# A change to a kernel

A Trainium2 kernel in raw Bass for eight cores. Each change is traced through the code before it is run; then its result is given, and at the end why.

## The inputs

From the reference program:

~~~python
kernel_name = 'mk_recurrent_d1_jaxref_2048_9d3a5e'
def setup_inputs(seed: int = 0):
    np.random.seed(seed)
    _w = jnp.asarray
    def _L0_attn_setup():
        import jax, jax.numpy as jnp
        import numpy as np
        D_HEAD = 64
        WINDOW = 64
        ROPE_BASE = 10000.0
        def _rope(x):
            L, d = (x.shape[-2], x.shape[-1])
            half = d // 2
            inv_freq = 1.0 / ROPE_BASE ** (jnp.arange(half, dtype=jnp.float32) / half)
            ang = jnp.arange(L, dtype=jnp.float32)[:, None] * inv_freq
            cos, sin = (jnp.cos(ang), jnp.sin(ang))
            x1, x2 = (x[..., :half], x[..., half:])
            return jnp.concatenate([x1 * cos - x2 * sin, x1 * sin + x2 * cos], axis=-1)
        key = jax.random.key(seed)
        ks = jax.random.split(key, 4)
        B, L, D, H = (4, 2048, 2048, 2048)
        nh = H // D_HEAD
        S = 16
        u = jax.random.normal(ks[0], (B, L, D), jnp.float32)
        Wqkv = jax.random.normal(ks[1], (3 * H, D), jnp.float32) / np.sqrt(D)
        bqkv = jnp.zeros((3 * H,), jnp.float32)
        Wo = jax.random.normal(ks[2], (D, H), jnp.float32) / np.sqrt(H)
        bo = jnp.zeros((D,), jnp.float32)
        sinks = jax.random.normal(ks[3], (nh, S, D_HEAD), jnp.float32) / np.sqrt(D_HEAD)
        return {'u': u, 'Wqkv': Wqkv, 'bqkv': bqkv, 'Wo': Wo, 'bo': bo, 'sinks': sinks}
    _L0_attn_in = _L0_attn_setup()
    def _L0_ffn_setup():
        import jax, jax.numpy as jnp
        import numpy as np
        HIDDEN = 2048
        INTER = 8192
        BATCH, LOCAL_SEQ = (2, 4096)
        key = jax.random.key(seed)
        k1, k2, k3 = jax.random.split(key, 3)
        h_shard = jax.random.normal(k1, (BATCH, LOCAL_SEQ, HIDDEN), dtype=jnp.float32)
        w_gate_up = jax.random.normal(k2, (2 * INTER, HIDDEN), dtype=jnp.float32) * 0.02
        w_down = jax.random.normal(k3, (HIDDEN, INTER), dtype=jnp.float32) * 0.02
        return {'h_shard': h_shard, 'w_gate_up': w_gate_up, 'w_down': w_down}
    _L0_ffn_in = _L0_ffn_setup()
    _d = {
        "L0_attn_u": _L0_attn_in["u"],
        "L0_attn_Wqkv": _L0_attn_in["Wqkv"],
        "L0_attn_bqkv": _L0_attn_in["bqkv"],
        "L0_attn_Wo": _L0_attn_in["Wo"],
        "L0_attn_bo": _L0_attn_in["bo"],
        "L0_attn_sinks": _L0_attn_in["sinks"],
        "L0_ffn_w_gate_up": _L0_ffn_in["w_gate_up"],
        "L0_ffn_w_down": _L0_ffn_in["w_down"],
    }
    _x0 = _d["L0_attn_u"]
    _d["L0_attn_u"] = jax.random.normal(jax.random.fold_in(jax.random.key(seed), 1), (2, 4096, 2048), dtype=_x0.dtype)
    del _x0
    return _d
~~~

## The kernel

This version passes the check below. Parts that the changes do not touch are left out, as marked.

~~~python
import numpy as np
from contextlib import ExitStack
import concourse.bass as bass
import concourse.mybir as mybir
from concourse.bass_utils import run_bass_kernel_spmd
F32 = mybir.dt.float32
BF16 = mybir.dt.bfloat16
AF = mybir.ActivationFunctionType
OP = mybir.AluOpType
B, L, D = 2, 4096, 2048
NCORE = 8
TOK = 1024
HALO = 64
EXT = TOK + 2 * HALO
NT = EXT // 128
DH, NH, NS = 64, 32, 16
NG = 8
NCH = 64
NEG = -1.0e30
BIG = 3.0e38
SW = 272
NSLOT_RING = 6
LO_CH = 26
CHUNKS = [1, 3, 3, 3, 3, 3, 3, 3, 4, 38]
NPT = 128
LAG = 4
def chunk_base(st):
    return sum(CHUNKS[:st])
def stage_units(st):
    out = []
    ch = list(range(chunk_base(st), chunk_base(st + 1)))
    def chunk():
        if ch:
            c = ch.pop(0)
            out.extend([("g", c, 0), ("g", c, 1), ("u", c, 0), ("u", c, 1)])
    if st == 0:
        for tt in range(NT):
            out.extend([("v", 0, tt), ("v", 1, tt)])
    if st < NG:
        out.extend([("q", st, i) for i in range(4)])
        chunk()
        out.extend([("k", st, i) for i in range(6)])
        chunk()
        if st >= 2:
            out.extend([("v", st, tt) for tt in range(NT)])
    while ch:
        chunk()
    return out
WEIGHT = {"q": 8, "k": 6, "v": 4, "g": 8, "u": 8}
NST = len(CHUNKS)
def steps_of(st):
    if st < 1 or st > NG:
        return 0, 0
    return 16 * (st - 1), 16 * st + (LAG if st == NG else 0)
def steps_after(st, k):
    lo, hi = steps_of(st)
    us = stage_units(st)
    tot = sum(WEIGHT[u[0]] for u in us)
    before = sum(WEIGHT[u[0]] for u in us[:k])
    upto = before + WEIGHT[us[k][0]]
    return range(lo + before * (hi - lo) // tot, lo + upto * (hi - lo) // tot)
def unit_table():
    idx = {}
    for st in range(NST):
        for u in stage_units(st):
            idx[u] = len(idx)
    return idx
UNIT = unit_table()
NU = len(UNIT)
def slot_list():
    slots, end = [], []
    for st in range(NST):
        for kind, x, i in stage_units(st):
            if kind == "v" and i == 0:
                for part in range(2):
                    slots.append(("v", x, part))
                    end.append(UNIT[("v", x, NT - 1)] + 1)
            elif kind == "q" and i % 2 == 0:
                slots.append(("q", x, i // 2))
                end.append(UNIT[("q", x, i + 1)] + 1)
            elif kind == "k" and i % 3 == 0:
                slots.append(("k", x, i // 3))
                end.append(UNIT[("k", x, i + 2)] + 1)
            elif kind in ("g", "u") and i == 0:
                slots.append((kind, x, 0))
                end.append(UNIT[(kind, x, 1)] + 1)
# ... lines 87 to 93 left out
SLOTS, SLOT_END = slot_list()
SLOT = {s: i for i, s in enumerate(SLOTS)}
NSLOT = len(SLOTS)
Q_RANGE = [(0, 512), (512, 512)]
K_RANGE = [(0, 384), (384, 384), (768, 384)]
def build_program():
    nc = bass.Bass("TRN2", target_bir_lowering=False)
    def din(name, shape):
        return nc.dram_tensor(name, shape, F32, kind="ExternalInput").ap()
# ... lines 103 to 109 left out
    d_snk_n = din("sinks_n", [32, 16 * 128])
    d_cos = din("cos_t", [128, EXT])
    d_sin = din("sin_t", [128, EXT])
    d_msk = din("masks", [128, 3 * 288])
    d_id = din("ident", [128, 128])
    d_out = nc.dram_tensor("out_t", [16, 128, TOK], F32, kind="ExternalOutput").ap()
    d_o = nc.dram_tensor("o_scr", [16, 128, TOK], BF16, kind="Internal").ap()
    base = (nc.sbuf_base + 63) // 64 * 64
    top = [base]
    def sb(name, shape, dt, at=None):
        per = int(np.prod(shape[1:])) * (4 if dt == F32 else 2)
        off = top[0] if at is None else at[0]
        t = nc.alloc_sbuf_tensor_at(name, shape, dt, offset=off)
        (top if at is None else at)[0] = off + (per + 31) // 32 * 32
        return t
# ... lines 125 to 138 left out
    hg_at = top[0]
# ... lines 140 to 147 left out
    def hid(c):
        return h_lo[:, c, :] if c < LO_CH else h_hi[:, c - LO_CH, :]
    at = [lo_at]
# ... lines 151 to 153 left out
    at = [hi_at]
    q_pad = [sb(f"q_pad{i}", [128, 2, 2, TOK], BF16, at) for i in range(2)]
    k_c = [sb(f"k_c{i}", [128, 2, EXT], BF16, at) for i in range(2)]
    v_p = [sb(f"v_p{i}", [128, NT, 2, 192], BF16, at) for i in range(2)]
    x1s = sb("x1s", [128, EXT], F32, at)
# ... lines 159 to 161 left out
    xr = [sb(f"xr{i}", [128, 2, 512], BF16, at) for i in range(2)]
    cos_t = sb("cos_sb", [128, EXT], F32, at)
    sin_t = sb("sin_sb", [128, EXT], F32, at)
    sm = [sb(f"sm{i}", [128, 2 * SW], F32, at) for i in range(2)]
    p_bf = [sb(f"p{i}", [128, 2 * SW], BF16, at) for i in range(3)]
    pt_sb = [sb(f"pt{i}", [128, 640], BF16, at) for i in range(2)]
    o_buf = [sb(f"o_buf{i}", [128, TOK], BF16, at) for i in range(2)]
    vb = [sb(f"vb{i}", [128, 256], F32, at) for i in range(2)]
    snk_n = sb("snk_n", [128, 16 * 128], BF16, at)
    snk_t = sb("snk_t", [128, 16 * NS], BF16, at)
    msk = sb("msk", [128, 3 * 288], F32, at)
    att_end = at[0]
    assert att_end <= nc.sbuf_usable_end, (att_end, nc.sbuf_usable_end)
    at = [xn_at]
# ... lines 176 to 178 left out
    at = [hg_at]
    ob = [sb(f"ob{i + 2}", [128, 512], F32, at) for i in range(2)] + ob_x
    at = [rest_at]
    ut = [sb(f"ut{i}", [128, 512], F32, at) for i in range(4)]
    assert at[0] <= nc.sbuf_usable_end
    with ExitStack() as es:
        eg = es.enter_context
        def ps(name, shape, dt):
            return eg(nc.psum_tensor(name, shape, dt))
        bank = [ps(f"bank{i}", [128, 512], F32) for i in range(4)]
        with ExitStack() as ln:
            ps_tr = [ln.enter_context(nc.psum_tensor(f"ps_tr{i}", [128, 8, 128], BF16))
                     for i in range(4)]
        ps_a = ps("ps_a", [128, 512], F32)
        ps_b = ps("ps_b", [128, 512], F32)
        ps_t = ps("ps_t", [128, 1024], BF16)
        ps_o = ps("ps_o", [128, 512], F32)
        def sem(name):
            return eg(nc.semaphore(name))
# ... lines 198 to 208 left out
        s_free = [sem(f"s_free{i}") for i in range(4)]
        s_tab = sem("s_tab")
        s_vb = [sem(f"s_vb{i}") for i in range(2)]
        s_snk = sem("s_snk")
        s_z = sem("s_z")
        s_rope = sem("s_rope")
        s_rel = [sem(f"s_rel{i}") for i in range(2)]
        s_tg = sem("s_tg")
        s_sc = sem("s_sc")
        s_mx = sem("s_mx")
        s_ex = sem("s_ex")
        s_nm = sem("s_nm")
        s_tp = sem("s_tp")
        s_pt = sem("s_pt")
        s_av = sem("s_av")
        s_oe = sem("s_oe")
        s_os = [sem(f"s_os{i}") for i in range(2)]
# ... lines 226 to 232 left out
        def n_ranges(r, p):
            return (r + 2 - p) // 2
        @block.sync
        def _(s):
# ... lines 237 to 239 left out
            s.dma_start(out=vb[0][:], in_=d_vb[0:1, :].broadcast_to([128, 256])).then_inc(s_vb[0], 16)
            s.dma_start(out=vb[1][:], in_=d_vb[1:2, :].broadcast_to([128, 256])).then_inc(s_vb[1], 16)
            for tt in range(4, NT):
                s.wait_ge(s_xn, tt - 3)
                s.dma_start(out=u_tok[tt % 4][:],
                            in_=d_u[tt * 128:(tt + 1) * 128, :]).then_inc(s_u[tt % 4], 16)
            s.dma_start(out=b_qk[:], in_=d_bqk).then_inc(s_tab, 16)
            s.dma_start(out=cos_t[:], in_=d_cos).then_inc(s_tab, 16)
            s.dma_start(out=sin_t[:], in_=d_sin).then_inc(s_tab, 16)
            s.dma_start(out=msk[:], in_=d_msk).then_inc(s_tab, 16)
            s.dma_start(out=bo_pc[:], in_=d_bo).then_inc(s_tab, 16)
            s.wait_ge(s_z, 5)
            for g in range(NG):
                if g >= 2:
                    s.wait_ge(s_sc, 16 * (g - 1))
                for i in range(5):
                    r = 5 * g + i
                    s.wait_ge(s_rope, r + 1)
                    off, ln = Q_RANGE[i] if i < 2 else K_RANGE[i - 2]
                    for x in range(2):
                        for h in range(4):
                            row = 64 * (h % 2) + 32 * x
                            if i < 2:
                                dst = q_pad[g % 2][row:row + 32, h // 2, h % 2, off:off + ln]
                            else:
                                dst = k_c[g % 2][row:row + 32, h // 2, off:off + ln]
                            s.dma_start(out=dst, in_=xr[r % 2][32 * h:32 * h + 32, x, 0:ln]
                                        ).then_inc(s_rel[r % 2], 16)
                if g >= 1 and g + 1 < NG:
                    gn = g + 1
                    n = UNIT[("v", gn - 2, NT - 1)]
                    s.wait_ge(s_free[n % 4], n // 4 + 1)
                    s.dma_start(out=vb[gn % 2][:], in_=d_vb[gn:gn + 1, :].broadcast_to([128, 256])
                                ).then_inc(s_vb[gn % 2], 16)
# ... lines 274 to 292 left out
        def _(g):
# ... lines 294 to 296 left out
            g.memset(v_p[0][:], 0.0).then_inc(s_z, 1)
            g.memset(v_p[1][:], 0.0).then_inc(s_z, 1)
            g.memset(q_pad[0][:], 0.0).then_inc(s_z, 1)
            g.memset(q_pad[1][:], 0.0).then_inc(s_z, 1)
            g.memset(snk_n[:], 0.0).then_inc(s_z, 1)
            g.wait_ge(s_z, 5)
            g.dma_start(out=snk_n[0:32, :], in_=d_snk_n).then_inc(s_snk, 16)
            g.dma_start(out=snk_t[:], in_=d_snk_t).then_inc(s_snk, 16)
            for i in range(NSLOT_RING, NSLOT):
                g.wait_ge(s_mm, SLOT_END[i - NSLOT_RING])
# ... lines 307 to 309 left out
        def _(t):
            t.wait_ge(s_id, 16)
            def weights(kind, x, part):
                i = SLOT[(kind, x, part)]
                t.wait_ge(s_w[i % NSLOT_RING], 16 * (i // NSLOT_RING + 1))
                return ring[i % NSLOT_RING]
            def held(kind, x, part):
                return ring[SLOT[(kind, x, part)] % NSLOT_RING]
            def bank_of(n):
                if n >= 4:
                    t.wait_ge(s_free[n % 4], n // 4)
                return bank[n % 4]
            def values(x, tt):
                wa, wb = (weights if tt == 0 else held)("v", x, 0), (weights if tt == 0 else held)("v", x, 1)
                p = bank_of(UNIT[("v", x, tt)])
                for kc in range(16):
                    w = wa if kc < 8 else wb
                    ins = t.matmul(p[:, 0:256], xn[:, kc, tt * 128:(tt + 1) * 128],
                                   w[:, (kc % 8) * 256:(kc % 8 + 1) * 256],
                                   start=(kc == 0), stop=(kc == 15))
                ins.then_inc(s_mm, 1)
            def project(w, p, lo, ln):
                for kc in range(16):
                    ins = t.matmul(p[:, 0:ln], w[:, kc * 128:(kc + 1) * 128],
                                   xn[:, kc, lo:lo + ln], start=(kc == 0), stop=(kc == 15))
                ins.then_inc(s_mm, 1)
            def scores(j):
                g, pp, qt = j // 16, j // 8 % 2, j % 8
                c = j // 8
                if j % 16 == 0:
                    for p in range(2):
                        t.wait_ge(s_rel[p], 128 * n_ranges(5 * g + 4, p))
                if j >= 1:
                    t.wait_ge(s_mx, j)
                q = [q_pad[g % 2][:, pp, hh, qt * 128:(qt + 1) * 128] for hh in range(2)]
                keys = k_c[g % 2][:, pp, qt * 128:qt * 128 + 256]
                snk = snk_t[:, c * NS:(c + 1) * NS]
                t.matmul(ps_a[:, 0:256], q[0], keys, start=True, stop=True)
                t.matmul(ps_a[:, 256:272], q[0], snk, start=True, stop=True)
                t.matmul(ps_b[:, 16:272], q[1], keys, start=True, stop=True)
                t.matmul(ps_b[:, 0:16], q[1], snk, start=True, stop=True).then_inc(s_sc, 1)
            def transposes(j):
                t.wait_ge(s_nm, j + 1)
                if j >= 1:
                    t.wait_ge(s_pt, j)
                p = p_bf[j % 3]
                for n, col in enumerate((0, 128, 256, 288, 416)):
                    ins = t.transpose(ps_t[:, n * 128:(n + 1) * 128], p[:, col:col + 128], id_bf[:])
                ins.then_inc(s_tp, 1)
            def weighted(j):
                g, pp, qt = j // 16, j // 8 % 2, j % 8
                c = j // 8
                if j % 16 == 0:
                    n = UNIT[("v", g, NT - 1)]
                    t.wait_ge(s_free[n % 4], n // 4 + 1)
                t.wait_ge(s_pt, j + 1)
                if j >= 1:
                    t.wait_ge(s_oe, j)
                pt, v = pt_sb[j % 2], v_p[g % 2]
                o = ps_o[:, 0:128]
                t.matmul(o, v[:, qt, pp, 0:128], pt[:, 0:128], start=True, stop=False)
                t.matmul(o, v[:, qt + 1, pp, 0:128], pt[:, 128:256], start=False, stop=False)
                t.matmul(o, snk_n[:, c * 128:(c + 1) * 128], pt[:, 256:384], start=False, stop=False)
                t.matmul(o, v[:, qt, pp, 64:192], pt[:, 384:512], start=False, stop=False)
                t.matmul(o, v[:, qt + 1, pp, 64:192], pt[:, 512:640], start=False,
                         stop=True).then_inc(s_av, 1)
            for st in range(NST):
                for k, (kind, x, i) in enumerate(stage_units(st)):
# ... lines 378 to 404 left out
                    for j in steps_after(st, k):
                        if j == 0:
                            t.wait_ge(s_snk, 32)
                            t.wait_ge(s_z, 5)
                        if j < NPT:
# ... lines 410 to 414 left out
            for i in range(2):
                n = UNIT[("u", NCH - 1, i)]
                t.wait_ge(s_free[n % 4], n // 4 + 1)
            for oc in range(16):
                n = NU + 4 * oc
# ... lines 420 to 439 left out
        def _(v):
            def statistics(tt):
                v.wait_ge(s_u[tt % 4], 16 * (tt // 4 + 1))
                if tt >= 2:
                    v.wait_ge(s_xn, tt - 1)
                for n in range(4):
                    v.bn_stats(stats[tt % 2][:, n, :], u_tok[tt % 4][:, n * 512:(n + 1) * 512])
                v.drain()
                v.bn_aggr(mv[tt % 2][:], stats[tt % 2][:].rearrange("p a b -> p (a b)"))
                v.drain()
                v.tensor_scalar_add(var[tt % 2][:], mv[tt % 2][:, 1:2], 1e-5).then_inc(s_var, 1)
            def reciprocal_deviation(tt):
                v.wait_ge(s_sq, tt + 1)
                v.reciprocal(rstd[tt % 2][:], sq[tt % 2][:])
                v.drain()
                v.tensor_scalar(nmr[tt % 2][:], mv[tt % 2][:, 0:1], rstd[tt % 2][:], -1.0,
                                OP.mult, OP.mult).then_inc(s_st, 1)
            def first_half(tt):
                v.wait_ge(s_tr, 2 * tt + 1)
                v.tensor_copy(xn[:, 0:8, tt * 128:(tt + 1) * 128],
                              ps_tr[(2 * tt) % 4][:]).then_inc(s_x0, 1)
            def evict_values(x, tt):
                n = UNIT[("v", x, tt)]
                v.wait_ge(s_mm, n + 1)
                if tt == 0:
                    if x < 2:
                        v.wait_ge(s_z, x + 1)
                    v.wait_ge(s_vb[x % 2], 16 * (x // 2 + 1))
                    if x >= 2:
                        v.wait_ge(s_av, 16 * (x - 1))
                dst = v_p[x % 2][:, tt, :, :].rearrange("p a (b c) -> p a b c", b=3)[:, :, 0:3:2, :]
                v.tensor_tensor(dst,
                                bank[n % 4][:, 0:256].rearrange("p (a b c) -> p a b c", a=2, b=2),
                                vb[x % 2][:].rearrange("p (a b c) -> p a b c", a=2, b=2),
                                OP.add).then_inc(s_free[n % 4], 1)
            def rotate(kind, x, i):
                parts = 2 if kind == "q" else 3
                off, ln = (Q_RANGE if kind == "q" else K_RANGE)[i % parts]
                lo = off + HALO if kind == "q" else off
                r = 5 * x + (i % parts) + (0 if kind == "q" else 2)
                n, n1 = UNIT[(kind, x, i)], UNIT[(kind, x, i - parts)]
                col = 4 * x + (1 if kind == "q" else 3)
                cs, sn, x1 = cos_t[:, lo:lo + ln], sin_t[:, lo:lo + ln], x1s[:, off:off + ln]
                p, b2 = bank[n % 4][:, 0:ln], b_qk[:, col:col + 1]
                v.wait_ge(s_mm, n + 1)
                v.drain()
                v.scalar_tensor_tensor(tB[:, 0:ln], p, b2, sn, OP.add, OP.mult)
                v.scalar_tensor_tensor(tC[:, 0:ln], p, b2, cs, OP.add, OP.mult).then_inc(s_free[n % 4], 1)
                v.wait_ge(s_free[n1 % 4], n1 // 4 + 1)
                v.tensor_tensor(tA[:, 0:ln], x1, cs, OP.mult)
                v.tensor_tensor(x1, x1, sn, OP.mult)
                if r >= 2:
                    v.wait_ge(s_rel[r % 2], 128 * (r // 2))
                v.drain()
                v.tensor_tensor(xr[r % 2][:, 0, 0:ln], tA[:, 0:ln], tB[:, 0:ln], OP.subtract)
                v.tensor_tensor(xr[r % 2][:, 1, 0:ln], x1, tC[:, 0:ln], OP.add).then_inc(s_rope, 1)
            def gate(x, i):
                n = UNIT[("g", x, i)]
                v.wait_ge(s_tg, 2 * x + i + 1)
                v.scalar_tensor_tensor(hg[i][:], tg[i][:], 1.0, bank[n % 4][:],
                                       OP.add, OP.mult).then_inc(s_free[n % 4], 1)
            def hidden(x, i, silu):
# ... lines 502 to 511 left out
                else:
                    v.drain()
                    v.scalar_tensor_tensor(dst, hg[i][:], 0.5, bank[n % 4][:],
                                           OP.mult, OP.mult).then_inc(s_free[n % 4], 1)
            def maxima(j):
                v.wait_ge(s_sc, j + 1)
                if j >= 2:
                    v.wait_ge(s_ex, j - 1)
                qt = j % 8
                mo = 288 * (0 if qt == 0 else (2 if qt == 7 else 1))
                v.tensor_tensor_reduce(sm[j % 2][:, 0:SW], ps_a[:, 0:SW], msk[:, mo + 16:mo + 288],
                                       -0.125, BIG, OP.add, OP.min, n2[j % 2][:, 0:1])
                v.tensor_tensor_reduce(sm[j % 2][:, SW:2 * SW], ps_b[:, 0:SW], msk[:, mo:mo + SW],
                                       -0.125, BIG, OP.add, OP.min, n2[j % 2][:, 1:2]).then_inc(s_mx, 1)
            def normalise(j):
                v.wait_ge(s_ex, j + 1)
                v.reciprocal(rc[j % 2][:], rs[j % 3][:])
                v.drain()
                p = p_bf[j % 3]
                v.tensor_scalar_mul(p[:, 0:SW], p[:, 0:SW], rc[j % 2][:, 0:1])
                v.tensor_scalar_mul(p[:, SW:2 * SW], p[:, SW:2 * SW], rc[j % 2][:, 1:2]).then_inc(s_nm, 1)
            def evict_transposes(j):
                v.wait_ge(s_tp, j + 1)
                if j >= 2:
                    v.wait_ge(s_av, j - 1)
                v.tensor_copy(pt_sb[j % 2][:], ps_t[:, 0:640]).then_inc(s_pt, 1)
# ... lines 538 to 550 left out
            for st in range(NST):
                for k, (kind, x, i) in enumerate(stage_units(st)):
# ... lines 553 to 560 left out
                    for j in steps_after(st, k):
# ... lines 562 to 565 left out
                        if 3 <= j < NPT + 3:
                            evict_transposes(j - 3)
            for m in range(32):
# ... lines 569 to 574 left out
                v.scalar_tensor_tensor(ob[m % 4][:], bank[n % 4][:], bo_pc[:, oc:oc + 1], tg[hf][:],
                                       OP.add, OP.mult).then_inc(s_free[n % 4], 1)
                v.wait_ge(s_ut[m % 4], 16 * (m // 4 + 1))
                v.drain()
                v.tensor_tensor(ob[m % 4][:], ob[m % 4][:], ut[m % 4][:], OP.add).then_inc(s_ob, 1)
        @block.scalar
        def _(sc):
            def deviation(tt):
                sc.wait_ge(s_var, tt + 1)
                sc.activation(sq[tt % 2][:], var[tt % 2][:], AF.Sqrt).then_inc(s_sq, 1)
            def normal(tt):
                sc.wait_ge(s_st, tt + 1)
                if tt >= 2:
                    sc.wait_ge(s_tr, 2 * (tt - 1))
                sc.activation(xn_tok[tt % 2][:], u_tok[tt % 4][:], AF.Identity,
                              bias=nmr[tt % 2][:], scale=rstd[tt % 2][:]).then_inc(s_xn, 1)
            def second_half(tt):
                sc.wait_ge(s_tr, 2 * tt + 2)
                sc.activation(xn[:, 8:16, tt * 128:(tt + 1) * 128], ps_tr[(2 * tt + 1) % 4][:],
                              AF.Copy).then_inc(s_x1, 1)
            def first_features(kind, x, i):
                parts = 2 if kind == "q" else 3
                off, ln = (Q_RANGE if kind == "q" else K_RANGE)[i]
                n = UNIT[(kind, x, i)]
                col = 4 * x + (0 if kind == "q" else 2)
                sc.wait_ge(s_mm, n + 1)
                if i == 0 and (x or kind == "k"):
                    sc.wait_ge(s_rope, 5 * x + (0 if kind == "q" else 2))
                sc.activation(x1s[:, off:off + ln], bank[n % 4][:, 0:ln], AF.Identity,
                              bias=b_qk[:, col:col + 1]).then_inc(s_free[n % 4], 1)
            def gate(x, i, silu):
                n = UNIT[("g", x, i)]
                sc.wait_ge(s_mm, n + 1)
                if x >= 1:
                    m = UNIT[("u", x - 1, i)]
                    sc.wait_ge(s_free[m % 4], m // 4 + 1)
                if silu:
                    sc.activation(tg[i][:], bank[n % 4][:], AF.Silu).then_inc(s_free[n % 4], 1)
                else:
                    sc.activation(tg[i][:], bank[n % 4][:], AF.Tanh, scale=0.5).then_inc(s_tg, 1)
            def exponentials(j):
                sc.wait_ge(s_mx, j + 1)
                if j >= 3:
                    sc.wait_ge(s_tp, j - 2)
                for hh in range(2):
                    cols = slice(hh * SW, (hh + 1) * SW)
                    ins = sc.activation(p_bf[j % 3][:, cols], sm[j % 2][:, cols], AF.Exp,
                                        bias=n2[j % 2][:, hh:hh + 1], scale=-1.0,
                                        accum_out=rs[j % 3][:, hh:hh + 1])
                ins.then_inc(s_ex, 1)
            def evict_weighted(j):
                c, qt = j // 8, j % 8
                sc.wait_ge(s_av, j + 1)
                if qt == 0 and c >= 2:
                    sc.wait_ge(s_os[c % 2], 16 * (c // 2))
                sc.activation(o_buf[c % 2][:, qt * 128:(qt + 1) * 128], ps_o[:, 0:128],
                              AF.Copy).then_inc(s_oe, 1)
                if qt == 7:
                    sc.wait_ge(s_oe, j + 1)
                    sc.dma_start(out=d_o[c], in_=o_buf[c % 2][:]).then_inc(s_os[c % 2], 16)
            deviation(0)
            normal(0)
# ... lines 637 to 642 left out
            for st in range(NST):
                for k, (kind, x, i) in enumerate(stage_units(st)):
# ... lines 645 to 648 left out
                    for j in steps_after(st, k):
                        if 1 <= j < NPT + 1:
                            exponentials(j - 1)
                        if 4 <= j < NPT + 4:
                            evict_weighted(j - 4)
            for m in range(32):
                oc, hf = m // 2, m % 2
                n = NU + 4 * oc + hf
                sc.wait_ge(s_mm, NU + 10 * oc + 7 + hf)
                if m >= 2:
                    q = NU + 4 * (oc - 1) + 2 + hf
                    sc.wait_ge(s_free[q % 4], q // 4 + 1)
                sc.activation(tg[hf][:], bank[n % 4][:], AF.Silu).then_inc(s_free[n % 4], 1)
                sc.drain().then_inc(s_gs, 1)
    mybir.codegen_inst_isa_subclasses(nc)
    return nc
def _prep_inputs(L0_attn_u, L0_attn_Wqkv, L0_attn_bqkv, L0_attn_Wo, L0_attn_bo,
# ... lines 666 to 672 left out
    sinks = np.asarray(L0_attn_sinks, dtype=f)
    Wgu = np.asarray(L0_ffn_w_gate_up, dtype=f)
    Wd = np.asarray(L0_ffn_w_down, dtype=f)
    def rows_of(g, x):
        return np.concatenate([np.arange(64 * h + 32 * x, 64 * h + 32 * x + 32)
                               for h in range(4 * g, 4 * g + 4)])
    def stationary(W):
        return W.reshape(128, 16, 128).transpose(2, 1, 0).reshape(128, 2048)
    w_slots = np.empty((NSLOT, 128, 2048), f)
    for n, (kind, x, part) in enumerate(SLOTS):
        if kind == "v":
            W = Wqkv[4096 + 256 * x:4096 + 256 * (x + 1), 1024 * part:1024 * (part + 1)]
            w_slots[n] = W.reshape(256, 8, 128).transpose(2, 1, 0).reshape(128, 2048)
        elif kind in ("q", "k"):
            w_slots[n] = stationary(Wqkv[(0 if kind == "q" else 2048) + rows_of(x, part)])
        elif kind in ("g", "u"):
# ... lines 689 to 702 left out
    sinks_n = np.zeros((32, 16 * 128), f)
    for c in range(16):
        for hh in range(2):
            sk = sinks[2 * c + hh]
            sinks_t[64 * hh:64 * hh + 64, c * NS:(c + 1) * NS] = sk.T
            sinks_n[16 * hh:16 * hh + 16, c * 128 + 64 * hh:c * 128 + 64 * hh + 64] = sk
    ident = np.eye(128, dtype=f)
# ... lines 710 to 713 left out
    for c in range(NCORE):
        b, q4 = c // 4, c % 4
        start = q4 * TOK
        u_ext = np.zeros((EXT, D), f)
        lo, hi = max(0, start - HALO), min(L, start + TOK + HALO)
# ... lines 719 to 722 left out
        cos_t = np.ascontiguousarray(np.tile(np.cos(ang).astype(f), (4, 1)))
        sin_t = np.ascontiguousarray(np.tile(np.sin(ang).astype(f), (4, 1)))
        ii, jj = np.arange(128)[:, None], np.arange(256)[None, :]
        masks = np.zeros((128, 3, 288), f)
        for v in range(3):
            mm = np.where((jj >= ii) & (jj <= ii + 128), 0.0, NEG).astype(f)
            if v == 0 and q4 == 0:
                mm[:, 0:64] = NEG
            if v == 2 and q4 == 3:
                mm[:, 192:256] = NEG
            masks[:, v, 16:272] = mm
        in_maps.append(dict(
            u_ext=u_ext, u_t=u_t, w_slots=w_slots, b_qk=b_qk, v_bias=v_bias, bo_pc=bo_pc,
            sinks_t=sinks_t, sinks_n=sinks_n, cos_t=cos_t, sin_t=sin_t,
            masks=np.ascontiguousarray(masks.reshape(128, 3 * 288)), ident=ident))
    return in_maps
def kernel(L0_attn_u, L0_attn_Wqkv, L0_attn_bqkv, L0_attn_Wo, L0_attn_bo,
           L0_attn_sinks, L0_ffn_w_gate_up, L0_ffn_w_down):
    in_maps = _prep_inputs(L0_attn_u, L0_attn_Wqkv, L0_attn_bqkv, L0_attn_Wo,
                           L0_attn_bo, L0_attn_sinks, L0_ffn_w_gate_up,
                           L0_ffn_w_down)
    nc = build_program()
    res = run_bass_kernel_spmd(nc, in_maps, core_ids=list(range(NCORE)))
    out = np.empty((B, L, D), np.float32)
    for c in range(NCORE):
        b, q4 = c // 4, c % 4
        out[b, q4 * TOK:(q4 + 1) * TOK] = res.results[c]["out_t"].reshape(D, TOK).T
    return out
~~~

## The check

Each version is built for the chip and then run in the instruction-level simulator with its race detector on. The run must end, and the outputs must be finite and agree with the reference within bounds. A version can fail by a data race, a semaphore race, a deadlock, NaN or inf, wrong values, a read of memory that it has not written, or a refusal by the build. The simulator fills memory that was never written with NaN and refuses most reads of bytes that still belong to an earlier tile.

## Change 1, to the kernel above

~~~diff
--- before.py
+++ after.py
@@ -18,10 +18,10 @@
 NCH = 64
 NEG = -1.0e30
 BIG = 3.0e38
-SW = 272
+SW = 208
 NSLOT_RING = 6
-LO_CH = 26
-CHUNKS = [1, 3, 3, 3, 3, 3, 3, 3, 4, 38]
+LO_CH = 23
+CHUNKS = [2, 4, 2, 2, 2, 2, 2, 2, 5, 41]
 NPT = 128
 LAG = 4
 def chunk_base(st):
@@ -29,22 +29,25 @@
 def stage_units(st):
     out = []
     ch = list(range(chunk_base(st), chunk_base(st + 1)))
-    def chunk():
-        if ch:
-            c = ch.pop(0)
-            out.extend([("g", c, 0), ("g", c, 1), ("u", c, 0), ("u", c, 1)])
+    halves = [(kind, c) for c in ch for kind in ("g", "u")]
+    def half_chunk():
+        if halves:
+            kind, c = halves.pop(0)
+            out.extend([(kind, c, 0), (kind, c, 1)])
     if st == 0:
         for tt in range(NT):
             out.extend([("v", 0, tt), ("v", 1, tt)])
     if st < NG:
-        out.extend([("q", st, i) for i in range(4)])
-        chunk()
-        out.extend([("k", st, i) for i in range(6)])
-        chunk()
+        for i in range(2):
+            out.extend([("q", st, i), ("q", st, i + 2)])
+            half_chunk()
+        for i in range(3):
+            out.extend([("k", st, i), ("k", st, i + 3)])
+            half_chunk()
         if st >= 2:
             out.extend([("v", st, tt) for tt in range(NT)])
-    while ch:
-        chunk()
+    while halves:
+        half_chunk()
     return out
 WEIGHT = {"q": 8, "k": 6, "v": 4, "g": 8, "u": 8}
 NST = len(CHUNKS)
@@ -55,10 +58,9 @@
 def steps_after(st, k):
     lo, hi = steps_of(st)
     us = stage_units(st)
-    tot = sum(WEIGHT[u[0]] for u in us)
-    before = sum(WEIGHT[u[0]] for u in us[:k])
-    upto = before + WEIGHT[us[k][0]]
-    return range(lo + before * (hi - lo) // tot, lo + upto * (hi - lo) // tot)
+    w = [0 if i < 2 else WEIGHT[u[0]] for i, u in enumerate(us)]
+    tot, before = sum(w), sum(w[:k])
+    return range(lo + before * (hi - lo) // tot, lo + (before + w[k]) * (hi - lo) // tot)
 def unit_table():
     idx = {}
     for st in range(NST):
@@ -71,19 +73,19 @@
     slots, end = [], []
     for st in range(NST):
         for kind, x, i in stage_units(st):
-            if kind == "v" and i == 0:
-                for part in range(2):
-                    slots.append(("v", x, part))
-                    end.append(UNIT[("v", x, NT - 1)] + 1)
-            elif kind == "q" and i % 2 == 0:
-                slots.append(("q", x, i // 2))
-                end.append(UNIT[("q", x, i + 1)] + 1)
-            elif kind == "k" and i % 3 == 0:
-                slots.append(("k", x, i // 3))
-                end.append(UNIT[("k", x, i + 2)] + 1)
-            elif kind in ("g", "u") and i == 0:
-                slots.append((kind, x, 0))
-                end.append(UNIT[(kind, x, 1)] + 1)
+            if kind == "v":
+                use = [("v", x, 0), ("v", x, 1)]
+            elif kind == "q":
+                use = [("q", x, i // 2)]
+            elif kind == "k":
+                use = [("k", x, i // 3)]
+            else:
+                use = [(kind, x, 0)]
+            for w in use:
+                if w not in slots:
+                    slots.append(w)
+                    end.append(0)
+                end[slots.index(w)] = UNIT[(kind, x, i)] + 1
     for oc in range(16):
         for s in range(4):
             slots.append(("d", oc, s))
@@ -107,10 +109,10 @@
     d_vb = din("v_bias", [NG, 256])
     d_bo = din("bo_pc", [128, 16])
     d_snk_t = din("sinks_t", [128, 16 * NS])
-    d_snk_n = din("sinks_n", [32, 16 * 128])
+    d_snk_n = din("sinks_n", [16, NG * 256])
     d_cos = din("cos_t", [128, EXT])
     d_sin = din("sin_t", [128, EXT])
-    d_msk = din("masks", [128, 3 * 288])
+    d_msk = din("masks", [128, 608])
     d_id = din("ident", [128, 128])
     d_out = nc.dram_tensor("out_t", [16, 128, TOK], F32, kind="ExternalOutput").ap()
     d_o = nc.dram_tensor("o_scr", [16, 128, TOK], BF16, kind="Internal").ap()
@@ -154,8 +156,10 @@
     at = [hi_at]
     q_pad = [sb(f"q_pad{i}", [128, 2, 2, TOK], BF16, at) for i in range(2)]
     k_c = [sb(f"k_c{i}", [128, 2, EXT], BF16, at) for i in range(2)]
-    v_p = [sb(f"v_p{i}", [128, NT, 2, 192], BF16, at) for i in range(2)]
-    x1s = sb("x1s", [128, EXT], F32, at)
+    v_t = [sb(f"v_t{i}", [128, NT, 256], BF16, at) for i in range(2)]
+    v_lo = [sb(f"v_lo{i}", [128, NT, 256], BF16, at) for i in range(2)]
+    v_up = [sb(f"v_up{i}", [128, NT, 256], BF16, at) for i in range(2)]
+    x1s = [sb(f"x1s{i}", [128, 512], F32, at) for i in range(2)]
     tA = sb("tA", [128, 512], F32, at)
     tB = sb("tB", [128, 512], F32, at)
     tC = sb("tC", [128, 512], F32, at)
@@ -164,12 +168,12 @@
     sin_t = sb("sin_sb", [128, EXT], F32, at)
     sm = [sb(f"sm{i}", [128, 2 * SW], F32, at) for i in range(2)]
     p_bf = [sb(f"p{i}", [128, 2 * SW], BF16, at) for i in range(3)]
-    pt_sb = [sb(f"pt{i}", [128, 640], BF16, at) for i in range(2)]
+    pt_sb = [sb(f"pt{i}", [128, 512], BF16, at) for i in range(2)]
     o_buf = [sb(f"o_buf{i}", [128, TOK], BF16, at) for i in range(2)]
     vb = [sb(f"vb{i}", [128, 256], F32, at) for i in range(2)]
-    snk_n = sb("snk_n", [128, 16 * 128], BF16, at)
+    snk_n = sb("snk_n", [16, NG * 256], BF16, [hg_at])
     snk_t = sb("snk_t", [128, 16 * NS], BF16, at)
-    msk = sb("msk", [128, 3 * 288], F32, at)
+    msk = sb("msk", [128, 608], F32, at)
     att_end = at[0]
     assert att_end <= nc.sbuf_usable_end, (att_end, nc.sbuf_usable_end)
     at = [xn_at]
@@ -189,8 +193,7 @@
         with ExitStack() as ln:
             ps_tr = [ln.enter_context(nc.psum_tensor(f"ps_tr{i}", [128, 8, 128], BF16))
                      for i in range(4)]
-        ps_a = ps("ps_a", [128, 512], F32)
-        ps_b = ps("ps_b", [128, 512], F32)
+        ps_s = [ps(f"ps_s{i}", [128, 512], F32) for i in range(2)]
         ps_t = ps("ps_t", [128, 1024], BF16)
         ps_o = ps("ps_o", [128, 512], F32)
         def sem(name):
@@ -222,6 +225,7 @@
         s_pt = sem("s_pt")
         s_av = sem("s_av")
         s_oe = sem("s_oe")
+        s_vs = [sem(f"s_vs{i}") for i in range(2)]
         s_os = [sem(f"s_os{i}") for i in range(2)]
         s_ol = sem("s_ol")
         s_ut = [sem(f"s_ut{i}") for i in range(4)]
@@ -248,7 +252,21 @@
             s.dma_start(out=sin_t[:], in_=d_sin).then_inc(s_tab, 16)
             s.dma_start(out=msk[:], in_=d_msk).then_inc(s_tab, 16)
             s.dma_start(out=bo_pc[:], in_=d_bo).then_inc(s_tab, 16)
-            s.wait_ge(s_z, 5)
+            s.wait_ge(s_snk, 32)
+            def value_halves(g):
+                n = UNIT[("v", g, NT - 1)]
+                s.wait_ge(s_free[n % 4], n // 4 + 1)
+                if g >= 2:
+                    s.wait_ge(s_av, 16 * (g - 1))
+                snk = snk_n[:, g * 256:(g + 1) * 256].rearrange("p (o f) -> p o f", o=1)
+                snk = snk.broadcast_to([16, NT, 256])
+                s.dma_start(out=v_lo[g % 2][0:64], in_=v_t[g % 2][0:64]).then_inc(s_vs[g % 2], 16)
+                s.dma_start(out=v_lo[g % 2][64:80], in_=snk).then_inc(s_vs[g % 2], 16)
+                s.dma_start(out=v_up[g % 2][16:80], in_=v_t[g % 2][64:128]).then_inc(s_vs[g % 2], 16)
+                s.dma_start(out=v_up[g % 2][0:16], in_=snk).then_inc(s_vs[g % 2], 16)
+            value_halves(0)
+            value_halves(1)
+            s.wait_ge(s_z, 2)
             for g in range(NG):
                 if g >= 2:
                     s.wait_ge(s_sc, 16 * (g - 1))
@@ -265,6 +283,8 @@
                                 dst = k_c[g % 2][row:row + 32, h // 2, off:off + ln]
                             s.dma_start(out=dst, in_=xr[r % 2][32 * h:32 * h + 32, x, 0:ln]
                                         ).then_inc(s_rel[r % 2], 16)
+                if g >= 2:
+                    value_halves(g)
                 if g >= 1 and g + 1 < NG:
                     gn = g + 1
                     n = UNIT[("v", gn - 2, NT - 1)]
@@ -294,13 +314,9 @@
             g.dma_start(out=id_bf[:], in_=d_id).then_inc(s_id, 16)
             for i in range(NSLOT_RING):
                 g.dma_start(out=ring[i][:], in_=d_w[i]).then_inc(s_w[i], 16)
-            g.memset(v_p[0][:], 0.0).then_inc(s_z, 1)
-            g.memset(v_p[1][:], 0.0).then_inc(s_z, 1)
             g.memset(q_pad[0][:], 0.0).then_inc(s_z, 1)
             g.memset(q_pad[1][:], 0.0).then_inc(s_z, 1)
-            g.memset(snk_n[:], 0.0).then_inc(s_z, 1)
-            g.wait_ge(s_z, 5)
-            g.dma_start(out=snk_n[0:32, :], in_=d_snk_n).then_inc(s_snk, 16)
+            g.dma_start(out=snk_n[:], in_=d_snk_n).then_inc(s_snk, 16)
             g.dma_start(out=snk_t[:], in_=d_snk_t).then_inc(s_snk, 16)
             for i in range(NSLOT_RING, NSLOT):
                 g.wait_ge(s_mm, SLOT_END[i - NSLOT_RING])
@@ -339,39 +355,40 @@
                 if j % 16 == 0:
                     for p in range(2):
                         t.wait_ge(s_rel[p], 128 * n_ranges(5 * g + 4, p))
-                if j >= 1:
-                    t.wait_ge(s_mx, j)
-                q = [q_pad[g % 2][:, pp, hh, qt * 128:(qt + 1) * 128] for hh in range(2)]
-                keys = k_c[g % 2][:, pp, qt * 128:qt * 128 + 256]
+                if j >= 2:
+                    t.wait_ge(s_mx, j - 1)
+                q = [q_pad[g % 2][:, pp, :, (2 * qt + b) * 64:(2 * qt + b + 1) * 64] for b in range(2)]
+                key = [k_c[g % 2][:, pp, (2 * qt + b) * 64:(2 * qt + b) * 64 + 192] for b in range(2)]
                 snk = snk_t[:, c * NS:(c + 1) * NS]
-                t.matmul(ps_a[:, 0:256], q[0], keys, start=True, stop=True)
-                t.matmul(ps_a[:, 256:272], q[0], snk, start=True, stop=True)
-                t.matmul(ps_b[:, 16:272], q[1], keys, start=True, stop=True)
-                t.matmul(ps_b[:, 0:16], q[1], snk, start=True, stop=True).then_inc(s_sc, 1)
+                ps = ps_s[j % 2]
+                t.matmul(ps[:, 0:192], q[0], key[0], start=True, stop=True)
+                t.matmul(ps[:, 192:208], q[0], snk, start=True, stop=True)
+                t.matmul(ps[:, 208:224], q[1], snk, start=True, stop=True)
+                t.matmul(ps[:, 224:416], q[1], key[1], start=True, stop=True).then_inc(s_sc, 1)
             def transposes(j):
                 t.wait_ge(s_nm, j + 1)
                 if j >= 1:
                     t.wait_ge(s_pt, j)
                 p = p_bf[j % 3]
-                for n, col in enumerate((0, 128, 256, 288, 416)):
+                for n, col in enumerate((0, 128, 208, 288)):
                     ins = t.transpose(ps_t[:, n * 128:(n + 1) * 128], p[:, col:col + 128], id_bf[:])
                 ins.then_inc(s_tp, 1)
             def weighted(j):
                 g, pp, qt = j // 16, j // 8 % 2, j % 8
-                c = j // 8
                 if j % 16 == 0:
                     n = UNIT[("v", g, NT - 1)]
                     t.wait_ge(s_free[n % 4], n // 4 + 1)
+                    t.wait_ge(s_vs[g % 2], 64 * (g // 2 + 1))
                 t.wait_ge(s_pt, j + 1)
-                if j >= 1:
+                if j >= 2 and j % 2 == 0:
                     t.wait_ge(s_oe, j)
-                pt, v = pt_sb[j % 2], v_p[g % 2]
-                o = ps_o[:, 0:128]
-                t.matmul(o, v[:, qt, pp, 0:128], pt[:, 0:128], start=True, stop=False)
-                t.matmul(o, v[:, qt + 1, pp, 0:128], pt[:, 128:256], start=False, stop=False)
-                t.matmul(o, snk_n[:, c * 128:(c + 1) * 128], pt[:, 256:384], start=False, stop=False)
-                t.matmul(o, v[:, qt, pp, 64:192], pt[:, 384:512], start=False, stop=False)
-                t.matmul(o, v[:, qt + 1, pp, 64:192], pt[:, 512:640], start=False,
+                pt = pt_sb[j % 2]
+                f = slice(pp * 128, (pp + 1) * 128)
+                o = [ps_o[:, (2 * (j % 2) + b) * 128:(2 * (j % 2) + b + 1) * 128] for b in range(2)]
+                t.matmul(o[0], v_t[g % 2][:, qt, f], pt[:, 0:128], start=True, stop=False)
+                t.matmul(o[0], v_lo[g % 2][0:80, qt + 1, f], pt[0:80, 128:256], start=False, stop=True)
+                t.matmul(o[1], v_up[g % 2][0:80, qt, f], pt[0:80, 256:384], start=True, stop=False)
+                t.matmul(o[1], v_t[g % 2][:, qt + 1, f], pt[:, 384:512], start=False,
                          stop=True).then_inc(s_av, 1)
             for st in range(NST):
                 for k, (kind, x, i) in enumerate(stage_units(st)):
@@ -405,7 +422,7 @@
                     for j in steps_after(st, k):
                         if j == 0:
                             t.wait_ge(s_snk, 32)
-                            t.wait_ge(s_z, 5)
+                            t.wait_ge(s_z, 2)
                         if j < NPT:
                             scores(j)
                         if 3 <= j < NPT + 3:
@@ -462,15 +479,10 @@
                 n = UNIT[("v", x, tt)]
                 v.wait_ge(s_mm, n + 1)
                 if tt == 0:
-                    if x < 2:
-                        v.wait_ge(s_z, x + 1)
                     v.wait_ge(s_vb[x % 2], 16 * (x // 2 + 1))
                     if x >= 2:
                         v.wait_ge(s_av, 16 * (x - 1))
-                dst = v_p[x % 2][:, tt, :, :].rearrange("p a (b c) -> p a b c", b=3)[:, :, 0:3:2, :]
-                v.tensor_tensor(dst,
-                                bank[n % 4][:, 0:256].rearrange("p (a b c) -> p a b c", a=2, b=2),
-                                vb[x % 2][:].rearrange("p (a b c) -> p a b c", a=2, b=2),
+                v.tensor_tensor(v_t[x % 2][:, tt, :], bank[n % 4][:, 0:256], vb[x % 2][:],
                                 OP.add).then_inc(s_free[n % 4], 1)
             def rotate(kind, x, i):
                 parts = 2 if kind == "q" else 3
@@ -479,7 +491,7 @@
                 r = 5 * x + (i % parts) + (0 if kind == "q" else 2)
                 n, n1 = UNIT[(kind, x, i)], UNIT[(kind, x, i - parts)]
                 col = 4 * x + (1 if kind == "q" else 3)
-                cs, sn, x1 = cos_t[:, lo:lo + ln], sin_t[:, lo:lo + ln], x1s[:, off:off + ln]
+                cs, sn, x1 = cos_t[:, lo:lo + ln], sin_t[:, lo:lo + ln], x1s[r % 2][:, 0:ln]
                 p, b2 = bank[n % 4][:, 0:ln], b_qk[:, col:col + 1]
                 v.wait_ge(s_mm, n + 1)
                 v.drain()
@@ -518,10 +530,12 @@
                 if j >= 2:
                     v.wait_ge(s_ex, j - 1)
                 qt = j % 8
-                mo = 288 * (0 if qt == 0 else (2 if qt == 7 else 1))
-                v.tensor_tensor_reduce(sm[j % 2][:, 0:SW], ps_a[:, 0:SW], msk[:, mo + 16:mo + 288],
+                m0 = 0 if qt == 0 else 208
+                m1 = 400 if qt == 7 else 192
+                v.tensor_tensor_reduce(sm[j % 2][:, 0:SW], ps_s[j % 2][:, 0:SW], msk[:, m0:m0 + SW],
                                        -0.125, BIG, OP.add, OP.min, n2[j % 2][:, 0:1])
-                v.tensor_tensor_reduce(sm[j % 2][:, SW:2 * SW], ps_b[:, 0:SW], msk[:, mo:mo + SW],
+                v.tensor_tensor_reduce(sm[j % 2][:, SW:2 * SW], ps_s[j % 2][:, SW:2 * SW],
+                                       msk[:, m1:m1 + SW],
                                        -0.125, BIG, OP.add, OP.min, n2[j % 2][:, 1:2]).then_inc(s_mx, 1)
             def normalise(j):
                 v.wait_ge(s_ex, j + 1)
@@ -530,11 +544,6 @@
                 p = p_bf[j % 3]
                 v.tensor_scalar_mul(p[:, 0:SW], p[:, 0:SW], rc[j % 2][:, 0:1])
                 v.tensor_scalar_mul(p[:, SW:2 * SW], p[:, SW:2 * SW], rc[j % 2][:, 1:2]).then_inc(s_nm, 1)
-            def evict_transposes(j):
-                v.wait_ge(s_tp, j + 1)
-                if j >= 2:
-                    v.wait_ge(s_av, j - 1)
-                v.tensor_copy(pt_sb[j % 2][:], ps_t[:, 0:640]).then_inc(s_pt, 1)
             statistics(0)
             reciprocal_deviation(0)
             for tt in range(NT):
@@ -563,8 +572,6 @@
                             maxima(j)
                         if 2 <= j < NPT + 2:
                             normalise(j - 2)
-                        if 3 <= j < NPT + 3:
-                            evict_transposes(j - 3)
             for m in range(32):
                 oc, hf = m // 2, m % 2
                 n = NU + 4 * oc + 2 + hf
@@ -598,9 +605,10 @@
                 n = UNIT[(kind, x, i)]
                 col = 4 * x + (0 if kind == "q" else 2)
                 sc.wait_ge(s_mm, n + 1)
-                if i == 0 and (x or kind == "k"):
-                    sc.wait_ge(s_rope, 5 * x + (0 if kind == "q" else 2))
-                sc.activation(x1s[:, off:off + ln], bank[n % 4][:, 0:ln], AF.Identity,
+                r = 5 * x + i + (0 if kind == "q" else 2)
+                if r >= 2:
+                    sc.wait_ge(s_rope, r - 1)
+                sc.activation(x1s[r % 2][:, 0:ln], bank[n % 4][:, 0:ln], AF.Identity,
                               bias=b_qk[:, col:col + 1]).then_inc(s_free[n % 4], 1)
             def gate(x, i, silu):
                 n = UNIT[("g", x, i)]
@@ -622,13 +630,21 @@
                                         bias=n2[j % 2][:, hh:hh + 1], scale=-1.0,
                                         accum_out=rs[j % 3][:, hh:hh + 1])
                 ins.then_inc(s_ex, 1)
+            def evict_transposes(j):
+                sc.wait_ge(s_tp, j + 1)
+                if j >= 2:
+                    sc.wait_ge(s_av, j - 1)
+                sc.activation(pt_sb[j % 2][:], ps_t[:, 0:512], AF.Copy).then_inc(s_pt, 1)
             def evict_weighted(j):
                 c, qt = j // 8, j % 8
                 sc.wait_ge(s_av, j + 1)
-                if qt == 0 and c >= 2:
+                if qt == 1 and c >= 2:
                     sc.wait_ge(s_os[c % 2], 16 * (c // 2))
-                sc.activation(o_buf[c % 2][:, qt * 128:(qt + 1) * 128], ps_o[:, 0:128],
-                              AF.Copy).then_inc(s_oe, 1)
+                for hh in range(2):
+                    rows = slice(64 * hh, 64 * hh + 64)
+                    src = ps_o[rows, :].rearrange("p (b h q) -> p b h q", h=2, q=64)[:, :, hh, :]
+                    dst = o_buf[c % 2][rows, (qt - 1) * 128:(qt + 1) * 128].rearrange("p (b q) -> p b q", q=64)
+                    sc.activation(dst, src, AF.Copy).then_inc(s_oe, 1)
                 if qt == 7:
                     sc.wait_ge(s_oe, j + 1)
                     sc.dma_start(out=d_o[c], in_=o_buf[c % 2][:]).then_inc(s_os[c % 2], 16)
@@ -649,7 +665,9 @@
                     for j in steps_after(st, k):
                         if 1 <= j < NPT + 1:
                             exponentials(j - 1)
-                        if 4 <= j < NPT + 4:
+                        if 3 <= j < NPT + 3:
+                            evict_transposes(j - 3)
+                        if 4 <= j < NPT + 4 and j % 2 == 1:
                             evict_weighted(j - 4)
             for m in range(32):
                 oc, hf = m // 2, m % 2
@@ -700,12 +718,11 @@
     v_bias = np.ascontiguousarray(bqkv[4096:].reshape(NG, 256))
     bo_pc = np.ascontiguousarray(bo.reshape(16, 128).T)
     sinks_t = np.empty((128, 16 * NS), f)
-    sinks_n = np.zeros((32, 16 * 128), f)
+    sinks_n = np.ascontiguousarray(sinks.transpose(1, 0, 2).reshape(NS, NH * DH))
     for c in range(16):
         for hh in range(2):
             sk = sinks[2 * c + hh]
             sinks_t[64 * hh:64 * hh + 64, c * NS:(c + 1) * NS] = sk.T
-            sinks_n[16 * hh:16 * hh + 16, c * 128 + 64 * hh:c * 128 + 64 * hh + 64] = sk
     ident = np.eye(128, dtype=f)
     _lg = f(np.log(10000.0))
     _ex = (np.arange(32, dtype=f) / f(32)).astype(f)
@@ -722,19 +739,19 @@
         ang = (inv32[:, None] * pos.astype(f)).astype(f).astype(np.float64)
         cos_t = np.ascontiguousarray(np.tile(np.cos(ang).astype(f), (4, 1)))
         sin_t = np.ascontiguousarray(np.tile(np.sin(ang).astype(f), (4, 1)))
-        ii, jj = np.arange(128)[:, None], np.arange(256)[None, :]
-        masks = np.zeros((128, 3, 288), f)
-        for v in range(3):
-            mm = np.where((jj >= ii) & (jj <= ii + 128), 0.0, NEG).astype(f)
-            if v == 0 and q4 == 0:
-                mm[:, 0:64] = NEG
-            if v == 2 and q4 == 3:
-                mm[:, 192:256] = NEG
-            masks[:, v, 16:272] = mm
+        ii, jj = np.arange(64)[:, None], np.arange(192)[None, :]
+        mid = np.where((jj >= ii) & (jj <= ii + 128), 0.0, NEG).astype(f)
+        first, last = mid.copy(), mid.copy()
+        if q4 == 0:
+            first[:, 0:64] = NEG
+        if q4 == 3:
+            last[:, 128:192] = NEG
+        gap = np.zeros((64, NS), f)
+        masks = np.tile(np.concatenate([first, gap, mid, gap, last], axis=1), (2, 1))
         in_maps.append(dict(
             u_ext=u_ext, u_t=u_t, w_slots=w_slots, b_qk=b_qk, v_bias=v_bias, bo_pc=bo_pc,
             sinks_t=sinks_t, sinks_n=sinks_n, cos_t=cos_t, sin_t=sin_t,
-            masks=np.ascontiguousarray(masks.reshape(128, 3 * 288)), ident=ident))
+            masks=np.ascontiguousarray(masks), ident=ident))
     return in_maps
 def kernel(L0_attn_u, L0_attn_Wqkv, L0_attn_bqkv, L0_attn_Wo, L0_attn_bo,
            L0_attn_sinks, L0_ffn_w_gate_up, L0_ffn_w_down):
~~~

### Trace

1. The diff in order:
- Constants: `SW` 208, `LO_CH` 23, `CHUNKS` [2,4,2,2,2,2,2,2,5,41].
- `stage_units` interleaves q, k pairs with half chunks. `steps_after` gives the first two units weight 0. `slot_list` ends a slot at its last user.
- `sinks_n` becomes [16, 2048] and `masks` [128, 608].
- SBUF: `v_p` becomes `v_t`, `v_lo`, `v_up`; `x1s` becomes two halves; `pt_sb` shrinks; `snk_n` is placed at `[hg_at]`.
- PSUM: `ps_a`, `ps_b` become `ps_s[2]`. Semaphore `s_vs[2]` is new.
- Sync gains `value_halves`. GpSimd loses three memsets.
- PE: new scores, four transposes, four weighted matmuls.
- Vector: plain `evict_values`, new masks, transposes eviction moved out.
- Scalar: new `x1s` wait, `evict_transposes`, paired `evict_weighted`.
- Host: new sink and mask layouts.

2. Chunks. The first nine sum to 2+4+12+5 = 23, which is `LO_CH`; with 41 the total is 64 = `NCH`. So every chunk computed during attention lands in `h_lo`, and `h_hi`, which shares bytes with attention buffers, starts at stage 9.

3. Space. `v_t/v_lo/v_up` take 6·9·256·2 = 27648 against 13824, so +13824. The rest: `x1s` −512, `sm` −1024, `p_bf` −768, `pt_sb` −512, `snk_n` −4096 (moved out), `msk` −1024. The sum is +5888. If the low hidden buffer precedes `hi_at`, three chunks of 2048 bytes move it down by 6144. The net is −256, so `att_end` does not grow; the base declaration is left out.

4. Scores. Block b of tile qt uses 64 queries of two heads (M = 128) and keys from (2qt+b)·64, 192 wide. Bank columns: 0:192 keys, 192:208 sinks, 208:224 sinks, 224:416 keys, inside 512. Each matmul is its own group, so a cleared written-bit costs nothing. Masks: first 0:192, gap 192:208, mid 208:400, gap 400:416, last 416:608. `m0` 0 or 208 reads keys then gap; `m1` 192 or 400 reads gap then keys. These match.
`s_mx >= j - 1` covers the reader of `ps_s[j % 2]` two steps back.

5. Does the transposed data pair with the value rows? Column 128:256 gives rows 0:64 = keys 128..191 and 64:80 = sinks; `v_lo` holds `v_t[0:64]` and sinks there. Column 208:336 gives sinks in 0:16 and keys 0..63 in 16:80; `v_up` holds sinks and `v_t[64:128]`. Column 288:416 is keys 64..191, the whole tile qt+1. The contraction of 80 partitions starts at 0 in both operands. The pairing is right.

6. Weighted sums. o[0] is opened and closed before o[1] opens, so the second start flag clears bits of a finished sum only. For j = 0, 1 all four column blocks of `ps_o` fill; `evict_weighted(1)` waits `s_av >= 2` and adds 2 to `s_oe`; `weighted(2)` waits `s_oe >= 2`. For qt = 7, `s_oe >= j + 1` is the even count produced by the pairs. The output slice (qt−1)·128 to (qt+1)·128 covers four blocks of 64. No reader meets a PE write in that bank.

7. `x1s[r % 2]`: Scalar for range r waits `s_rope >= r - 1`, so rotation r−2 is finished. The pair order q0,q2,q1,q3 keeps r ascending.

8. Can sync block for ever? `value_halves(g)` for g ≥ 2 waits for the last value unit of stage g and `s_av >= 16*(g-1)`. Those weighted steps, with lag, fall early in stage g, and their inputs come from earlier stages. The releases needed by stage g's rotations are issued before it. Group g+1 and its `vb` load come after, needed in stage g+1. No cycle appears.
`s_vs` gets 64 per group and is awaited in full, which the Trainium skill's DMA page requires. `v_t` for x ≥ 2 is rewritten after `s_av >= 16*(x-1)`, which lies behind the `s_vs` wait of group x−2. The DMA reads are closed too.

9. Now `snk_n`. `sb("snk_n", [16, NG * 256], BF16, [hg_at])` puts 2048·2 = 4096 bytes at `hg_at` on partitions 0..15, through a throwaway list. Who else owns those bytes? `hg_at = top[0]` is taken right before omitted lines 140 to 147; the declaration of `hg` is not printed. The marker's name, and the later reuse of it for two `ob` tiles of 2048 bytes, place `hg[0]` and `hg[1]` there. The diff leaves those lines alone.

10. When is `hg` written? Vector's `gate(x, i)` writes `hg[i]` after `s_tg >= 2*x+i+1`. That count includes two increments for every chunk from x = 0, so the tanh path starts with chunk 0 and runs through the attention stages. In stage 0 the order is values, q0, q2, then g(0,0), g(0,1). Thus `hg[0]` is written already in stage 0.

11. Is that write ordered with `snk_n`'s accesses? The old `snk_n` had its own bytes. Now the GpSimd DMA fills it and signals `s_snk`; sync and PE wait on that, but Vector's gate does not. Sync's `value_halves(0)` and `(1)` read `snk_n` twice each after the value units, signalling only `s_vs`, on which only PE's `weighted(0)`, in stage 1, waits. Vector's path to g(0,0) includes waits on `s_mm`, `s_free`, `s_tg`, `s_tab` and `s_vb`; none follows those DMAs. The write to partitions 0..15 and the DMA reads are therefore unordered.

12. Does a later stage mend it? `value_halves(2)` reads columns 512:768 in stage 2, bytes 1024:1536 of `hg[0]`, after chunk 0 has overwritten them. Sinks for groups 2 to 7 are then gate products (groups 4 to 7 from `hg[1]`). The gates that follow are unordered with those reads as well. The sinks would be lost even with kind timing, but the race is met earlier, in stage 0.

13. Weighing. The remaining changes trace through. The overlap of `snk_n` with `hg` puts unordered write and read pairs on the same bytes on every schedule, from stage 0 on; lost sink values rank second. The one soft point is the unprinted declaration of `hg`. The forecast is a data race.

Verdict before the run: it fails with a data race (chance of passing: 6 in 100).

### Result

The version was refused by the build.

~~~text
AssertionError: matmul: the stationary operand (lhsT) lowers to [[4096, 128], [1024, 2], [1, 64]], which must be a [K, M] pattern with exactly one free dimension (got 3 dims including the partition dim); slice or rearrange lhsT so its free dims merge (the compiler back end: "RHS AP can only have one free dimension")
  line 761, in kernel: nc = build_program()
  line 325, in build_program: @block.tensor
  line 427, in _: scores(j)
  line 364, in scores: t.matmul(ps[:, 0:192], q[0], key[0], start=True, stop=True)
~~~

## Trying a fix

The refused lhsT is `q[0]`. `q_pad` has a 1024-column row per head, so `[:, pp, :, 64 columns]` gives `[1024, 2], [1, 64]`: two runs 1024 elements apart, not one free dimension; `[4096, 128]` is the partition step. The new pairing of two heads in `scores` set this off, for `q[1]` too. The repair puts both heads' 64 queries of a block side by side. The relocation DMAs already place them, so storing (block, head, query) there needs no copy. The value operands have one free dimension. The patch also takes up steps 9 to 12: `snk_n` at `hg_at` likely shares bytes with `hg`. Partitions 96 to 111 of `v_lo[0]` are unused and hold 4608 bytes each, enough for its 4096.

~~~diff
--- before.py
+++ after.py
@@ -155,5 +155,5 @@
     assert at[0] <= hi_at
     at = [hi_at]
-    q_pad = [sb(f"q_pad{i}", [128, 2, 2, TOK], BF16, at) for i in range(2)]
+    q_pad = [sb(f"q_pad{i}", [128, 2, 2 * TOK], BF16, at) for i in range(2)]
     k_c = [sb(f"k_c{i}", [128, 2, EXT], BF16, at) for i in range(2)]
     v_t = [sb(f"v_t{i}", [128, NT, 256], BF16, at) for i in range(2)]
@@ -172,5 +172,5 @@
     o_buf = [sb(f"o_buf{i}", [128, TOK], BF16, at) for i in range(2)]
     vb = [sb(f"vb{i}", [128, 256], F32, at) for i in range(2)]
-    snk_n = sb("snk_n", [16, NG * 256], BF16, [hg_at])
+    snk_n = v_lo[0][96:112, :, :].rearrange("p n f -> p (n f)")
     snk_t = sb("snk_t", [128, 16 * NS], BF16, at)
     msk = sb("msk", [128, 608], F32, at)
@@ -278,9 +278,12 @@
                         for h in range(4):
                             row = 64 * (h % 2) + 32 * x
+                            src = xr[r % 2][32 * h:32 * h + 32, x, 0:ln]
                             if i < 2:
-                                dst = q_pad[g % 2][row:row + 32, h // 2, h % 2, off:off + ln]
+                                dst = q_pad[g % 2][row:row + 32, h // 2, :].rearrange(
+                                    "p (n e q) -> p n e q", e=2, q=64)[:, off // 64:(off + ln) // 64, h % 2, :]
+                                src = src.rearrange("p (n q) -> p n q", q=64)
                             else:
                                 dst = k_c[g % 2][row:row + 32, h // 2, off:off + ln]
-                            s.dma_start(out=dst, in_=xr[r % 2][32 * h:32 * h + 32, x, 0:ln]
+                            s.dma_start(out=dst, in_=src
                                         ).then_inc(s_rel[r % 2], 16)
                 if g >= 2:
@@ -317,5 +320,5 @@
             g.memset(q_pad[0][:], 0.0).then_inc(s_z, 1)
             g.memset(q_pad[1][:], 0.0).then_inc(s_z, 1)
-            g.dma_start(out=snk_n[:], in_=d_snk_n).then_inc(s_snk, 16)
+            g.dma_start(out=snk_n[:, 0:NG * 256], in_=d_snk_n).then_inc(s_snk, 16)
             g.dma_start(out=snk_t[:], in_=d_snk_t).then_inc(s_snk, 16)
             for i in range(NSLOT_RING, NSLOT):
@@ -358,5 +361,5 @@
                 if j >= 2:
                     t.wait_ge(s_mx, j - 1)
-                q = [q_pad[g % 2][:, pp, :, (2 * qt + b) * 64:(2 * qt + b + 1) * 64] for b in range(2)]
+                q = [q_pad[g % 2][:, pp, (2 * qt + b) * 128:(2 * qt + b + 1) * 128] for b in range(2)]
                 key = [k_c[g % 2][:, pp, (2 * qt + b) * 64:(2 * qt + b) * 64 + 192] for b in range(2)]
                 snk = snk_t[:, c * NS:(c + 1) * NS]
~~~

Each stationary operand is now 128 adjacent columns, head 0's queries before head 1's, as the masks and `evict_weighted` expect. `q_pad` keeps its 8192 bytes per partition and every DMA count stays. `snk_n` takes no bytes of its own; PE and the value DMAs touch only partitions 0 to 79 of `v_lo[0]`, and its last reads are covered by `s_vs`. The main risks are a refusal of the size-one broadcast or a left-out line that clashes with the new unit order. A pass is more likely than not. Chance of passing: 70 in 100.

The patched version passed the check.

The run confirms that the new `q_pad` order builds and gives values within bounds; it was not run on a chip. The patch cures the refusal and keeps the pairing of two heads. The `snk_n` hunks were not tested alone, so neither the overlap with `hg`, a guess at left-out lines, nor the need to move `snk_n` is proven. They tie `snk_n` to spare partitions of `v_lo[0]`, which a `v_lo` that used more partitions would take back.

## Why change 1 failed

The rule that decides the case comes from the build's message: lhsT must be a `[K, M]` pattern with exactly one free dimension. Two free dimensions with nonzero steps, each longer than one, merge where the outer step equals the inner step times the inner count; here that would be 1·64 = 64, and the outer step is 1024. Before the change the slice fixed `hh`, so each stationary operand was one run of 128 queries of a single head.

On a chip. The build refuses this version, so no program exists and nothing reaches a chip.

The trace in hindsight. Step 4 went wrong. It counted "two heads (M = 128)" and checked the bank columns and masks, but never wrote out the pattern of `q_pad[g % 2][:, pp, :, ...]`. It assumed that 2·64 = 128 elements made a legal stationary operand. Step 13 repeats the error when it says that the remaining changes trace through.

Steps 9 to 13 followed `snk_n` at `[hg_at]` against `hg`. No run had that overlap in a program that built, and it rests on an unprinted declaration of `hg`, so it is likely at most. A refusal by the build would in any case come before a race. The patched version moves `snk_n` away, so its pass does not settle the point. Step 11 also says that only `weighted(0)` waits on `s_vs`. In fact every `weighted` with `j % 16 == 0` waits on `s_vs[g % 2]`, so group 1 is awaited at j = 16.

To carry over. When a change folds two heads or blocks into one matmul, write out the stationary operand as [step, count] pairs from the buffer's shape and check that its free dimensions merge into one. An element count of 128 does not show it.
